# A five-engine, hand-synchronised software pipeline for four stacked residual GNN layers with layer norm, 32 graphs

A Trainium2 kernel in raw Bass, reviewed for correctness before it was run.

## The reference

~~~python
import numpy as np
import jax
import jax.numpy as jnp
def _softmax(x, axis=-1):
    return jax.nn.softmax(x, axis=axis)
def _gelu(x):
    return jax.nn.gelu(x, approximate=True)
def _silu(x):
    return jax.nn.silu(x)
def _sigmoid(x):
    return jax.nn.sigmoid(x)
def _layernorm(x, axis=-1, eps=1e-05):
    m = jnp.mean(x, axis=axis, keepdims=True)
    v = jnp.var(x, axis=axis, keepdims=True)
    return (x - m) / jnp.sqrt(v + eps)
def _scatter_add(tgt, idx, src, axis=0):
    return tgt.at[idx].add(src)
def _segment_sum(src, seg, n):
    return jax.ops.segment_sum(src, seg, n)
kernel_name = 'mk_adj_resnorm_d4_adj_r2_e26872'
def setup_inputs(seed: int=0):
    np.random.seed(seed)
    _w = jnp.asarray
    def _rec_inputs():
        import jax
        import jax.numpy as jnp
        _gk = jax.random.key(seed)
        x = 7.22e-05 + 1 * jax.random.normal(jax.random.fold_in(_gk, 1), (32, 256, 256), jnp.float32)
        _a = jax.random.bernoulli(jax.random.fold_in(_gk, 2), 0.015625, (32, 256, 256))
        _a = jnp.logical_or(_a, jnp.swapaxes(_a, -1, -2))
        _a = jnp.logical_or(_a, jnp.eye(256, dtype=bool))
        _af = _a.astype(jnp.float32)
        _af = _af * jax.random.uniform(jax.random.fold_in(_gk, 3), (32, 256, 256), jnp.float32, 0.05, 1)
        adj = _af
        return (x, adj)
    x, adj = _rec_inputs()
    def _L0_gnn_setup():
        import jax, jax.numpy as jnp
        import numpy as np
        B, N, D_IN, D_OUT = (4, 2048, 256, 256)
        key = jax.random.key(seed)
        k1, k2, k3, k4 = jax.random.split(key, 4)
        x = jax.random.normal(k1, (B, N, D_IN), dtype=jnp.float32)
        A_shape = jax.random.uniform(k2, (B, N, N), dtype=jnp.float32)
        w = jax.random.normal(k3, (D_IN, D_OUT), dtype=jnp.float32)
        a = jax.random.normal(k4, (D_OUT,), dtype=jnp.float32)
        return {'x': x, 'A_shape': A_shape, 'w': w, 'a': a}
    _L0_gnn_all = _L0_gnn_setup()
    _L0_gnn_in = {k: v for k, v in _L0_gnn_all.items() if k in ('w', 'a')}
    del _L0_gnn_all
    def _L1_gnn_setup():
        import jax, jax.numpy as jnp
        import numpy as np
        B, N, F_IN, F_HID, F_OUT = (32, 512, 256, 256, 256)
        def _gcn_layer(x, adj, W, b):
            support = jnp.einsum('bnf,fh->bnh', x, W)
            return jnp.einsum('bnm,bmh->bnh', adj, support) + b
        key = jax.random.key(seed)
        ks = jax.random.split(key, 8)
        def xavier(k, fan_in, fan_out):
            bound = float(np.sqrt(6.0 / (fan_in + fan_out)))
            return jax.random.uniform(k, (fan_in, fan_out), jnp.float32, -bound, bound)
        return {'batch_graph': jax.random.normal(ks[0], (B, N, F_IN), jnp.float32), 'adj': jax.random.uniform(ks[1], (B, N, N), jnp.float32), 'W1': xavier(ks[2], F_IN, F_HID), 'b1': jnp.zeros((F_HID,), jnp.float32), 'W2': xavier(ks[3], F_HID, F_HID), 'b2': jnp.zeros((F_HID,), jnp.float32), 'W3': xavier(ks[4], F_HID, F_OUT), 'b3': jnp.zeros((F_OUT,), jnp.float32)}
    _L1_gnn_all = _L1_gnn_setup()
    _L1_gnn_in = {k: v for k, v in _L1_gnn_all.items() if k in ('W1', 'b1', 'W2', 'b2', 'W3', 'b3')}
    del _L1_gnn_all
    def _L2_gnn_setup():
        import jax, jax.numpy as jnp
        import numpy as np
        B, N, DIN, DOUT = (8, 1024, 256, 256)
        EDGE_P = 0.01
        def _gcn_norm(adj):
            A = (adj != 0).astype(adj.dtype)
            eye = jnp.eye(A.shape[-1], dtype=A.dtype)
            A = jnp.maximum(A, eye)
            deg = A.sum(axis=-1)
            dinv = jnp.where(deg > 0, jax.lax.rsqrt(deg), 0.0)
            return dinv[..., :, None] * A * dinv[..., None, :]
        key = jax.random.key(seed)
        k1, k2, k3, k4 = jax.random.split(key, 4)
        inputs = jax.random.normal(k1, (B, N, DIN), dtype=jnp.float32)
        adj = (jax.random.uniform(k2, (B, N, N)) < EDGE_P).astype(jnp.float32)
        W = jax.random.normal(k3, (DIN, DOUT), dtype=jnp.float32) / np.sqrt(DIN)
        b = jax.random.normal(k4, (DOUT,), dtype=jnp.float32) * 0.01
        return {'inputs': inputs, 'adj': adj, 'W': W, 'b': b}
    _L2_gnn_all = _L2_gnn_setup()
    _L2_gnn_in = {k: v for k, v in _L2_gnn_all.items() if k in ('W', 'b')}
    del _L2_gnn_all
    def _L3_gnn_setup():
        import jax, jax.numpy as jnp
        import numpy as np
        EPS = 1e-06
        key = jax.random.key(seed)
        k1, k2, k3 = jax.random.split(key, 3)
        B, N, F, O = (8, 2048, 256, 256)
        x = jax.random.normal(k1, (B, N, F), dtype=jnp.float32)
        adj = jax.random.uniform(k2, (B, N, N), dtype=jnp.float32)
        W = jax.random.normal(k3, (O, 2 * F), dtype=jnp.float32) * (1.0 / np.sqrt(2 * F))
        return {'x': x, 'adj': adj, 'W': W}
    _L3_gnn_all = _L3_gnn_setup()
    _L3_gnn_in = {k: v for k, v in _L3_gnn_all.items() if k in ('W',)}
    del _L3_gnn_all
    return {'x': x, 'adj': adj, 'L0_gnn_w': _L0_gnn_in['w'], 'L0_gnn_a': _L0_gnn_in['a'], 'L1_gnn_W1': _L1_gnn_in['W1'], 'L1_gnn_b1': _L1_gnn_in['b1'], 'L1_gnn_W2': _L1_gnn_in['W2'], 'L1_gnn_b2': _L1_gnn_in['b2'], 'L1_gnn_W3': _L1_gnn_in['W3'], 'L1_gnn_b3': _L1_gnn_in['b3'], 'L2_gnn_W': _L2_gnn_in['W'], 'L2_gnn_b': _L2_gnn_in['b'], 'L3_gnn_W': _L3_gnn_in['W']}
def reference(x, adj, L0_gnn_w, L0_gnn_a, L1_gnn_W1, L1_gnn_b1, L1_gnn_W2, L1_gnn_b2, L1_gnn_W3, L1_gnn_b3, L2_gnn_W, L2_gnn_b, L3_gnn_W):
    import jax
    import jax.numpy as jnp
    def _L0_gnn_ref(x, A_shape, w, a):
        import jax, jax.numpy as jnp
        import numpy as np
        B, N, D_IN, D_OUT = (4, 2048, 256, 256)
        y = x @ w
        s = y @ a
        A = s[..., :, None] + s[..., None, :]
        A = jnp.tanh(A / 8.0) * 8.0
        A = jnp.where(A >= 0, A, 0.1 * A)
        A = jnp.exp(A) * A_shape
        A = A / jnp.sum(A, axis=-1, keepdims=True)
        A = A * jnp.sum(A_shape, axis=-1, keepdims=True)
        out = A @ x @ w
        return out
    def _L1_gnn_ref(batch_graph, adj, W1, b1, W2, b2, W3, b3):
        import jax, jax.numpy as jnp
        import numpy as np
        B, N, F_IN, F_HID, F_OUT = (32, 512, 256, 256, 256)
        def _gcn_layer(x, adj, W, b):
            support = jnp.einsum('bnf,fh->bnh', x, W)
            return jnp.einsum('bnm,bmh->bnh', adj, support) + b
        x = jax.nn.relu(_gcn_layer(batch_graph, adj, W1, b1))
        x = jax.nn.relu(_gcn_layer(x, adj, W2, b2))
        out = _gcn_layer(x, adj, W3, b3)
        return out
    def _L2_gnn_ref(inputs, adj, W, b):
        import jax, jax.numpy as jnp
        import numpy as np
        B, N, DIN, DOUT = (8, 1024, 256, 256)
        EDGE_P = 0.01
        def _gcn_norm(adj):
            A = (adj != 0).astype(adj.dtype)
            eye = jnp.eye(A.shape[-1], dtype=A.dtype)
            A = jnp.maximum(A, eye)
            deg = A.sum(axis=-1)
            dinv = jnp.where(deg > 0, jax.lax.rsqrt(deg), 0.0)
            return dinv[..., :, None] * A * dinv[..., None, :]
        norm = _gcn_norm(adj)
        h = jnp.einsum('bnf,fo->bno', inputs, W)
        agg = jnp.einsum('bnm,bmo->bno', norm, h)
        return jnp.tanh(agg + b)
    def _L3_gnn_ref(x, adj, W):
        import jax, jax.numpy as jnp
        import numpy as np
        EPS = 1e-06
        deg = jnp.sum(adj, axis=-1, keepdims=True)
        agg = jnp.einsum('bij,bjf->bif', adj, x) / jnp.maximum(deg, EPS)
        cat = jnp.concatenate([x, agg], axis=2)
        out = jnp.einsum('bnf,of->bno', cat, W)
        return jax.nn.relu(out)
    x = _layernorm(x + _L0_gnn_ref(x, adj, L0_gnn_w, L0_gnn_a), axis=-1)
    x = _layernorm(x + _L1_gnn_ref(x, adj, L1_gnn_W1, L1_gnn_b1, L1_gnn_W2, L1_gnn_b2, L1_gnn_W3, L1_gnn_b3), axis=-1)
    x = _layernorm(x + _L2_gnn_ref(x, adj, L2_gnn_W, L2_gnn_b), axis=-1)
    x = _layernorm(x + _L3_gnn_ref(x, adj, L3_gnn_W), axis=-1)
    return x
_drawn_inputs = setup_inputs
def setup_inputs(seed=0):
    import zlib
    import numpy as np
    out = dict(_drawn_inputs(seed))
    spreads = {'L1_gnn_b1': (0.0, 0.1), 'L1_gnn_b2': (0.0, 0.48), 'L1_gnn_b3': (0.0, 0.8)}
    factors = {'L2_gnn_b': 8.0}
    for name, (base, spread) in spreads.items():
        noise = np.random.default_rng([zlib.crc32(name.encode()), seed]).standard_normal(out[name].shape)
        drawn = base * np.exp(spread * noise) if base else spread * noise
        out[name] = jnp.asarray(drawn.astype(out[name].dtype))
    for name, factor in factors.items():
        out[name] = (out[name] * factor).astype(out[name].dtype)
    return out
~~~

## The kernel

A first version; none has passed the check yet.

The kernel runs four graph layers, each followed by a residual add and layer norm. Five graphs are in flight at different stages, and every engine runs one fixed order of stages per step. Products use a float32r high/low split in three passes to stay close to fp32. Counting semaphores, one increment per graph, order the engines. A four-step prologue, a loop over quads and a four-step epilogue share one step function.

~~~python
from contextlib import ExitStack
import concourse.bass as bass
from concourse import mybir
P = 128
F32 = mybir.dt.float32
F32R = mybir.dt.float32r
ALU = mybir.AluOpType
ACT = mybir.ActivationFunctionType
LN_EPS = 1e-5
DEG_EPS = 1e-6
RING = 4
def exists(g):
    return not isinstance(g, int) or g >= 0
def resnorm_gnn_stack(nc, x, adj, w0, a0, w1, b1, w2, b2, w3, b3, wg, bg, wc, out):
    G, N, F = x.shape
    NT = N // P
    assert NT == 2 and F == N
    QUADS = G // RING
    with ExitStack() as ctx:
        def sb(name, shape, dt=F32):
            return ctx.enter_context(nc.sbuf_tensor(name, [P, *shape], dt))
        def split(name, width=F):
            return sb(name + "_hi", [NT, width], F32R), sb(name + "_lo", [NT, width], F32R)
        def sem(name):
            return ctx.enter_context(nc.semaphore(name))
        eye = sb("eye", [NT, N])
        ident = eye[:, 0, 0:P]
        ones = sb("ones", [2])
        ones_r = sb("ones_r", [2], F32R)
        zero2 = sb("zero2", [NT])
        eps2 = sb("eps2", [NT])
        minus_half2 = sb("minus_half2", [NT])
        wait_pad = sb("wait_pad", [1])
        w0_raw = sb("w0_raw", [NT, F + 2])
        wa_col = sb("wa_col", [NT])
        raws = {n: sb(n + "_raw", [NT, F]) for n in ("w1", "w2", "w3", "wg")}
        wc_raw = sb("wc_raw", [NT, 2 * F])
        junk = sb("junk", [F])
        a_rows = sb("a_rows", [F])
        b3_rows = sb("b3_rows", [NT, F])
        bg_rows = sb("bg_rows", [NT, F])
        b1_col = sb("b1_col", [NT])
        b2_col = sb("b2_col", [NT])
        W0 = split("w0", F + 2)
        W1, W2, W3, WG = split("w1"), split("w2"), split("w3"), split("wg")
        WS, WN = split("w_self"), split("w_neigh")
        x_in = [sb(f"x_in{k}", [NT, F]) for k in range(RING)]
        adj_in = [sb(f"adj_in{k}", [NT, N]) for k in range(RING)]
        adjT = [split(f"adjT{k}", N) for k in range(RING)]
        linkT = [sb(f"linkT{k}", [NT, N], F32R) for k in range(RING)]
        rowsum = [sb(f"rowsum{k}", [NT]) for k in range(RING)]
        inv_deg = [sb(f"inv_deg{k}", [NT]) for k in range(RING)]
        adjT_full = [sb(f"adjT_full{k}", [NT, N]) for k in range(2)]
        xT, x1T, x2T, x3T = split("xT"), split("x1T"), split("x2T"), split("x3T")
        y = sb("y_hi", [NT, F + 2], F32R), sb("y_lo", [NT, F], F32R)
        s_col = sb("s_col", [NT])
        gate = sb("gate", [NT, N])
        gate_leaky = sb("gate_leaky", [NT, N])
        unused = sb("unused", [NT, N])
        eT_full = sb("eT_full", [NT, N])
        eT = split("eT", N)
        inv_esum = sb("inv_esum", [NT])
        ratio = sb("ratio", [NT])
        sup1, sup2, sup3 = split("sup1"), split("sup2"), split("sup3")
        h1T_full, h2T_full = sb("h1T_full", [NT, N]), sb("h2T_full", [NT, N])
        h1T, h2T = split("h1T", N), split("h2T", N)
        deg = sb("deg", [NT])
        dinv = [sb(f"dinv{k}", [NT]) for k in range(2)]
        msg = split("msg")
        agg = sb("agg", [NT, F])
        z = split("z")
        u_self = sb("u_self", [NT, F])
        pre_relu = sb("pre_relu", [NT, F])
        deg_floor = sb("deg_floor", [NT])
        res = [sb(f"res{n}", [NT, F]) for n in range(4)]
        x1 = sb("x1", [NT, F])
        x1_b3 = [sb(f"x1_b3_{k}", [NT, F]) for k in range(2)]
        x2 = [sb(f"x2_{k}", [NT, F]) for k in range(2)]
        x3 = [sb(f"x3_{k}", [NT, F]) for k in range(2)]
        x4 = [sb(f"x4_{k}", [NT, F]) for k in range(2)]
        stats = [sb(f"stats{n}", [NT, 6]) for n in range(4)]
        mean_var = [sb(f"mean_var{n}", [NT, 2]) for n in range(4)]
        var_eps = [sb(f"var_eps{n}", [NT]) for n in range(4)]
        neg_mean = [sb(f"neg_mean{n}", [NT]) for n in range(4)]
        rstd = [sb(f"rstd{n}", [NT]) for n in range(4)]
        shift = [sb(f"shift{n}", [NT]) for n in range(4)]
        BANK = 512
        psX = ctx.enter_context(nc.psum_tensor("psX", [P, 2, BANK], F32))
        psB = ctx.enter_context(nc.psum_tensor("psB", [P, 2, BANK], F32))
        psA, psC, psD, psU = (ctx.enter_context(nc.psum_tensor(n, [P, NT, F], F32)) for n in ("psA", "psC", "psD", "psU"))
        s_bcast = psX[:, 0, 0:N]
        in_sem = [sem(f"loaded{k}") for k in range(RING)]
        out_sem = [sem(f"stored{k}") for k in range(2)]
        w_sem, consts_sem, setup_w_sem, setup_hi_sem, setup_lo_sem, setup_pe_sem, wa_sem = (
            sem(n) for n in ("weights_loaded", "consts_ready", "w0_widened", "weights_hi", "weights_lo",
                             "wc_turned", "wa_ready"))
        eye_sem = sem("eye_cleared")
        (xT_mm, adjT_mm, y_mm, s_mm, Ay_mm, x1T_mm, sup1_mm, h1_mm, sup2_mm, h2_mm, sup3_mm, o3_mm, deg_mm,
         x2T_mm, msg_mm, agg_mm, x3T_mm, z_mm, u_mm, v_mm) = (sem(n) for n in (
            "xT_mm", "adjT_mm", "y_mm", "s_mm", "Ay_mm", "x1T_mm", "sup1_mm", "h1_mm", "sup2_mm", "h2_mm",
            "sup3_mm", "o3_mm", "deg_mm", "x2T_mm", "msg_mm", "agg_mm", "x3T_mm", "z_mm", "u_mm", "v_mm"))
        (xT_hi, adjT_ok, rowsum_ok, y_hi, gate_tanh, gate_ok, x1_ok, x1T_hi, sup1_hi, h1_full,
         sup2_hi, h2_full, sup3_hi, x2_ok, x2T_hi, msg_hi, agg_tanh, x3_ok, x3T_hi, z_hi, u_ok, x4_ok) = (
            sem(n) for n in ("xT_hi", "adjT_ok", "rowsum_ok", "y_hi", "gate_tanh", "gate_ok",
                             "x1_ok", "x1T_hi", "sup1_hi", "h1_full", "sup2_hi", "h2_full", "sup3_hi", "x2_ok",
                             "x2T_hi", "msg_hi", "agg_tanh", "x3_ok", "x3T_hi", "z_hi", "u_ok", "x4_ok"))
        (xT_lo, link_ok, adj_hi, gate_leaky_ok, s_ok, e_full, e_hi, esum_ok, ratio_ok, x1T_lo, sup1_lo, h1_hi, sup2_lo,
         h2_hi, sup3_lo, deg_ok, x2T_lo, msg_lo, agg_scaled, x3T_lo, z_lo, floor_ok, inv_deg_ok, v_ok) = (
            sem(n) for n in ("xT_lo", "link_ok", "adj_hi", "gate_leaky_ok", "s_ok", "e_full", "e_hi", "esum_ok", "ratio_ok",
                             "x1T_lo", "sup1_lo", "h1_hi", "sup2_lo", "h2_hi", "sup3_lo", "deg_ok", "x2T_lo",
                             "msg_lo", "agg_scaled", "x3T_lo", "z_lo", "floor_ok", "inv_deg_ok", "v_ok"))
        res_ok = [sem(f"res_ok{n}") for n in range(4)]
        stats_ok = [sem(f"stats_ok{n}") for n in range(4)]
        mv_ok = [sem(f"mean_var_ok{n}") for n in range(4)]
        adj_lo, e_lo, h1_lo, h2_lo, x1_b3_ok, dinv_ok = (
            sem(n) for n in ("adj_lo", "e_lo", "h1_lo", "h2_lo", "x1_b3_ok", "dinv_ok"))
        var_ok = [sem(f"var_ok{n}") for n in range(4)]
        rstd_ok = [sem(f"rstd_ok{n}") for n in range(4)]
        shift_ok = [sem(f"shift_ok{n}") for n in range(4)]
        N_WLOADS = 12
        N_CONSTS = 8
        block = ctx.enter_context(nc.Block())
        def steps(eng, step):
            for k in range(RING):
                step(k, 0, k)
            with eng.Fori(1, QUADS) as q:
                for k in range(RING):
                    step(q * RING + k, q, k)
            for k in range(RING):
                step(G + k, QUADS, k)
        def live(g):
            return not isinstance(g, int) or 0 <= g < G
        @block.sync
        def _(sp):
            def load(q, k):
                sp.dma_start(x_in[k][:], x_q[q, k]).then_inc(in_sem[k], 16)
                sp.dma_start(adj_in[k][:], adj_q[q, k]).then_inc(in_sem[k], 16)
            x_q = x.rearrange("(q k) (t p) f -> q k p t f", k=RING, p=P)
            adj_q = adj.rearrange("(q k) (t p) f -> q k p t f", k=RING, p=P)
            def rows(v):
                return v.rearrange("(a f) -> a f", a=1).broadcast_to([P, F])
            def cols(v):
                return v.rearrange("(t p) -> p t", p=P)
            load(0, 0)
            sp.dma_start(w0_raw[:, :, 0:F], w0.rearrange("(t p) h -> p t h", p=P)).then_inc(w_sem, 16)
            sp.dma_start(a_rows[:], rows(a0)).then_inc(w_sem, 16)
            for n, w in (("w1", w1), ("w2", w2), ("w3", w3), ("wg", wg)):
                sp.dma_start(raws[n][:], w.rearrange("(t p) h -> p t h", p=P)).then_inc(w_sem, 16)
            sp.dma_start(wc_raw[:], wc.rearrange("(t p) f -> p t f", p=P)).then_inc(w_sem, 16)
            with nc.allow_non_contiguous_dma(reason="two short columns, once"):
                sp.dma_start(b1_col[:], cols(b1)).then_inc(w_sem, 16)
                sp.dma_start(b2_col[:], cols(b2)).then_inc(w_sem, 16)
            sp.dma_start(b3_rows[:, 0, :], rows(b3)).then_inc(w_sem, 16)
            sp.dma_start(b3_rows[:, 1, :], rows(b3)).then_inc(w_sem, 16)
            sp.dma_start(bg_rows[:, 0, :], rows(bg)).then_inc(w_sem, 16)
            sp.dma_start(bg_rows[:, 1, :], rows(bg)).then_inc(w_sem, 16)
            for k in range(1, RING):
                load(0, k)
            with sp.Fori(1, QUADS) as q:
                for k in range(RING):
                    g = q * RING + k - RING
                    sp.wait_ge(adjT_mm, g + 1)
                    sp.wait_ge(rowsum_ok, g + 1)
                    sp.wait_ge(res_ok[0], g + 1)
                    load(q, k)
        @block.tensor
        def _(pe):
            def turn(dst, src, done):
                for rt in range(NT):
                    for ct in range(NT):
                        mm = pe.transpose(dst[:, ct, rt * P:(rt + 1) * P], src[:, rt, ct * P:(ct + 1) * P], ident)
                mm.then_inc(done, 1)
            def product(dst, left, right, done, widths=(F, F)):
                passes = [(l, r) for l in range(len(left)) for r in range(len(right)) if l + r < 2]
                for rt in range(NT):
                    n = 0
                    for ct in range(NT):
                        for l, r in passes:
                            w = widths[r]
                            mm = pe.matmul(dst[:, rt, 0:w], left[l][:, ct, rt * P:(rt + 1) * P],
                                           right[r][:, ct, 0:w], start=(n == 0), stop=(n == NT * len(passes) - 1),
                                           skip_group_check=True)
                            n += 1
                mm.then_inc(done, 1)
            def step(t, q, k):
                if live(t):
                    g, slot = t, k
                    pe.wait_ge(in_sem[slot], 32 * q + 32)
                    if exists(g - 1):
                        pe.wait_ge(gate_tanh, g)
                    turn(psX[:, 0, :].rearrange("p (t n) -> p t n", t=NT), x_in[slot], xT_mm)
                    if exists(g - 4):
                        pe.wait_ge(x2T_lo, g - 3)
                    turn(psA, adj_in[slot], adjT_mm)
                if live(t - 4):
                    g = t - 4
                    if live(g + 1):
                        pe.wait_ge(deg_ok, g + 2)
                    product(psU, x3T, WS, u_mm)
                if live(t - 3):
                    g = t - 3
                    pe.wait_ge(x2_ok, g + 1)
                    if live(g + 3):
                        pe.wait_ge(adjT_ok, g + 4)
                    turn(psA, x2[(k + 1) % 2], x2T_mm)
                if live(t - 2):
                    g = t - 2
                    pe.wait_ge(sup2_lo, g + 1)
                    product(psC, sup2, adjT[(k + 2) % RING], h2_mm)
                if live(t - 3):
                    g = t - 3
                    pe.wait_ge(x2T_lo, g + 1)
                    if exists(g - 1):
                        pe.wait_ge(z_lo, g)
                    product(psD, x2T, WG, msg_mm)
                if live(t - 1):
                    g = t - 1
                    pe.wait_ge(x1_ok, g + 1)
                    turn(psB[:, 0, :].rearrange("p (t n) -> p t n", t=NT), x1, x1T_mm)
                if live(t):
                    g = t
                    pe.wait_ge(xT_lo, g + 1)
                    product(psX, xT, W0, y_mm, (F + 2, F + 2))
                if live(t - 1):
                    g = t - 1
                    pe.wait_ge(x1T_lo, g + 1)
                    product(psB[:, 1, :].rearrange("p (t n) -> p t n", t=NT), x1T, W1, sup1_mm)
                if live(t - 3):
                    g = t - 3
                    pe.wait_ge(msg_lo, g + 1)
                    product(psD, (linkT[(k + 1) % RING],), msg, agg_mm)
                if live(t):
                    g = t
                    pe.wait_ge(s_ok, g + 1)
                    for rt in range(NT):
                        mm = pe.transpose(s_bcast[:, rt * P:(rt + 1) * P],
                                          s_col[:, rt:rt + 1].broadcast_to([P, P]), ident)
                    mm.then_inc(s_mm, 1)
                if live(t - 2):
                    g = t - 2
                    pe.wait_ge(h2_hi, g + 1)
                    pe.wait_ge(h2_lo, g + 1)
                    product(psC, h2T, W3, sup3_mm)
                if live(t - 4):
                    g = t - 4
                    pe.wait_ge(z_lo, g + 1)
                    pe.wait_ge(u_ok, g + 1)
                    product(psU, adjT[k], z, v_mm)
                if live(t - 1):
                    g = t - 1
                    pe.wait_ge(sup1_lo, g + 1)
                    pe.wait_ge(adj_hi, g + 1)
                    pe.wait_ge(adj_lo, g + 1)
                    product(psB[:, 0, :].rearrange("p (t n) -> p t n", t=NT), sup1, adjT[(k + 3) % RING], h1_mm)
                if live(t - 2):
                    g = t - 2
                    pe.wait_ge(sup3_lo, g + 1)
                    product(psC, adjT[(k + 2) % RING], sup3, o3_mm)
                if live(t):
                    g = t
                    pe.wait_ge(e_hi, g + 1)
                    pe.wait_ge(e_lo, g + 1)
                    if exists(g - 1):
                        pe.wait_ge(h1_full, g)
                    product(psB, eT, y, Ay_mm, (F + 2, F))
                if live(t - 2):
                    g = t - 2
                    pe.wait_ge(link_ok, g + 1)
                    if exists(g - 2):
                        pe.wait_ge(v_ok, g - 1)
                    for rt in range(NT):
                        for ct in range(NT):
                            mm = pe.matmul(psU[:, rt, 0:2], linkT[(k + 2) % RING][:, ct, rt * P:(rt + 1) * P],
                                           ones_r[:], start=(ct == 0), stop=(ct == NT - 1), skip_group_check=True)
                    mm.then_inc(deg_mm, 1)
                if live(t - 3):
                    g = t - 3
                    pe.wait_ge(x3_ok, g + 1)
                    turn(psD, x3[(k + 1) % 2], x3T_mm)
                if live(t - 1):
                    g = t - 1
                    pe.wait_ge(h1_hi, g + 1)
                    pe.wait_ge(h1_lo, g + 1)
                    if exists(g - 1):
                        pe.wait_ge(res_ok[1], g)
                    product(psC, h1T, W2, sup2_mm)
                if live(t - 3):
                    g = t - 3
                    pe.wait_ge(x3T_lo, g + 1)
                    product(psD, x3T, WN, z_mm)
            pe.wait_ge(w_sem, 16 * (N_WLOADS + 1))
            pe.wait_ge(consts_sem, N_CONSTS)
            turn(psC, wc_raw[:, :, 0:F], setup_pe_sem)
            turn(psD, wc_raw[:, :, F:2 * F], setup_pe_sem)
            pe.wait_ge(setup_lo_sem, 7)
            steps(pe, step)
        @block.scalar
        def _(act):
            def copy(dst, src, done):
                act.activation(dst, src, ACT.Identity).then_inc(done, 1)
            def apply_norm(n, dst, g, done):
                act.wait_ge(shift_ok[n], g + 1)
                for rt in range(NT):
                    ins = act.activation(dst[:, rt, :], res[n][:, rt, :], ACT.Identity, bias=shift[n][:, rt:rt + 1],
                                         scale=rstd[n][:, rt:rt + 1])
                ins.then_inc(done, 1)
            def step(t, q, k):
                if live(t):
                    g = t
                    act.wait_ge(xT_mm, g + 1)
                    copy(xT[0][:], psX[:, 0, :].rearrange("p (t n) -> p t n", t=NT), xT_hi)
                    act.wait_ge(adjT_mm, g + 1)
                    if exists(g - 2):
                        act.wait_ge(adj_lo, g - 1)
                    copy(adjT_full[k % 2][:], psA[:], adjT_ok)
                if live(t - 4):
                    g = t - 4
                    act.wait_ge(z_mm, g + 1)
                    copy(z[0][:], psD[:], z_hi)
                if live(t - 1):
                    apply_norm(0, x1, t - 1, x1_ok)
                if live(t - 4):
                    g = t - 4
                    act.wait_ge(u_mm, g + 1)
                    copy(u_self[:], psU[:], u_ok)
                if live(t - 3):
                    g = t - 3
                    act.wait_ge(x2T_mm, g + 1)
                    copy(x2T[0][:], psA[:], x2T_hi)
                if live(t - 2):
                    g = t - 2
                    act.wait_ge(h2_mm, g + 1)
                    for ht in range(NT):
                        ins = act.activation(h2T_full[:, ht, :], psC[:, ht, :], ACT.Relu, bias=b2_col[:, ht:ht + 1])
                    ins.then_inc(h2_full, 1)
                if live(t):
                    g = t
                    act.wait_ge(in_sem[k], 32 * q + 32)
                    if exists(g - 4):
                        act.wait_ge(inv_deg_ok, g - 3)
                    for rt in range(NT):
                        ins = act.activation(unused[:, rt, :], adj_in[k][:, rt, :], ACT.Identity,
                                             accum_out=rowsum[k][:, rt:rt + 1])
                    ins.then_inc(rowsum_ok, 1)
                if live(t - 3):
                    g = t - 3
                    act.wait_ge(msg_mm, g + 1)
                    act.wait_ge(dinv_ok, g + 1)
                    for rt in range(NT):
                        ins = act.activation(msg[0][:, rt, :], psD[:, rt, :], ACT.Identity,
                                             scale=dinv[(k + 1) % 2][:, rt:rt + 1])
                    ins.then_inc(msg_hi, 1)
                if live(t - 1):
                    g = t - 1
                    act.wait_ge(x1T_mm, g + 1)
                    copy(x1T[0][:], psB[:, 0, :].rearrange("p (t n) -> p t n", t=NT), x1T_hi)
                if live(t):
                    g = t
                    act.wait_ge(y_mm, g + 1)
                    copy(y[0][:, :, 0:F], psX[:, :, 0:F], y_hi)
                if live(t - 1):
                    g = t - 1
                    act.wait_ge(sup1_mm, g + 1)
                    copy(sup1[0][:], psB[:, 1, :].rearrange("p (t n) -> p t n", t=NT), sup1_hi)
                if live(t):
                    g = t
                    act.wait_ge(s_mm, g + 1)
                    for rt in range(NT):
                        ins = act.activation(gate[:, rt, :], s_bcast, ACT.Tanh, bias=s_col[:, rt:rt + 1])
                    ins.then_inc(gate_tanh, 1)
                if live(t - 3):
                    g = t - 3
                    act.wait_ge(agg_scaled, g + 1)
                    act.activation(agg[:], agg[:], ACT.Tanh).then_inc(agg_tanh, 1)
                if live(t):
                    g = t
                    act.wait_ge(gate_leaky_ok, g + 1)
                    act.activation(gate[:], gate_leaky[:], ACT.Exp, scale=8.0).then_inc(gate_ok, 1)
                if live(t - 2):
                    g = t - 2
                    act.wait_ge(sup3_mm, g + 1)
                    copy(sup3[0][:], psC[:], sup3_hi)
                if live(t - 1):
                    g = t - 1
                    act.wait_ge(h1_mm, g + 1)
                    for ht in range(NT):
                        ins = act.activation(h1T_full[:, ht, :], psB[:, 0, ht * N:(ht + 1) * N], ACT.Relu,
                                             bias=b1_col[:, ht:ht + 1])
                    ins.then_inc(h1_full, 1)
                if live(t - 3):
                    apply_norm(2, x3[(k + 1) % 2], t - 3, x3_ok)
                if live(t - 4):
                    g = t - 4
                    if exists(g - 2):
                        act.wait_ge(out_sem[k % 2], 8 * (g + 2) - 16 - 8 * (k % 2))
                    apply_norm(3, x4[k % 2], g, x4_ok)
                if live(t - 3):
                    g = t - 3
                    act.wait_ge(x3T_mm, g + 1)
                    copy(x3T[0][:], psD[:], x3T_hi)
                if live(t - 2):
                    apply_norm(1, x2[k % 2], t - 2, x2_ok)
                if live(t - 1):
                    g = t - 1
                    act.wait_ge(sup2_mm, g + 1)
                    copy(sup2[0][:], psC[:], sup2_hi)
                if live(t - 4):
                    g = t - 4
                    act.wait_ge(x4_ok, g + 1)
                    act.dma_start(out_q[q - 1, k], x4[k % 2][:]).then_inc(out_sem[k % 2], 16)
            out_q = out.rearrange("(q k) (t p) f -> q k p t f", k=RING, p=P)
            act.wait_ge(setup_w_sem, 1)
            copy(W0[0][:], w0_raw[:], setup_hi_sem)
            for n, w in (("w1", W1), ("w2", W2), ("w3", W3), ("wg", WG)):
                copy(w[0][:], raws[n][:], setup_hi_sem)
            act.wait_ge(setup_pe_sem, 2)
            copy(WS[0][:], psC[:], setup_hi_sem)
            copy(WN[0][:], psD[:], setup_hi_sem)
            steps(act, step)
            for s in out_sem:
                act.wait_ge(s, 16 * G // 2)
        @block.vector
        def _(dve):
            def rest(dst, full, hi, done):
                dve.tensor_tensor(dst, full, hi.bitcast(F32), ALU.subtract).then_inc(done, 1)
            def norm_stats(n, g):
                dve.wait_ge(res_ok[n], g + 1)
                for rt in range(NT):
                    ins = dve.bn_stats(stats[n][:, rt, :], res[n][:, rt, :])
                ins.then_inc(stats_ok[n], 1)
            def norm_mean_var(n, g):
                dve.wait_ge(stats_ok[n], g + 1)
                dve.memset(wait_pad[:], 0.0)
                for rt in range(NT):
                    ins = dve.bn_aggr(mean_var[n][:, rt, :], stats[n][:, rt, :])
                ins.then_inc(mv_ok[n], 1)
            def step(t, q, k):
                if live(t):
                    g = t
                    dve.wait_ge(xT_hi, g + 1)
                    rest(xT[1][:], psX[:, 0, :].rearrange("p (t n) -> p t n", t=NT), xT[0][:], xT_lo)
                if live(t - 4):
                    g = t - 4
                    dve.wait_ge(z_hi, g + 1)
                    rest(z[1][:], psD[:], z[0][:], z_lo)
                if live(t):
                    g = t
                    dve.wait_ge(adjT_ok, g + 1)
                    dve.scalar_tensor_tensor(out=linkT[k][:], in0=adjT_full[k % 2][:], scalar=0.0, in1=eye[:],
                                             op0=ALU.not_equal, op1=ALU.max).then_inc(link_ok, 1)
                if live(t - 1):
                    g = t - 1
                    dve.wait_ge(rowsum_ok, g + 1)
                    dve.tensor_scalar(deg_floor[:], rowsum[(k + 3) % RING][:], DEG_EPS, None,
                                      ALU.max).then_inc(floor_ok, 1)
                if live(t - 3):
                    g = t - 3
                    dve.wait_ge(x2T_hi, g + 1)
                    rest(x2T[1][:], psA[:], x2T[0][:], x2T_lo)
                if live(t - 1):
                    g = t - 1
                    dve.wait_ge(floor_ok, g + 1)
                    dve.reciprocal(inv_deg[(k + 3) % RING][:], deg_floor[:]).then_inc(inv_deg_ok, 1)
                if live(t - 2):
                    g = t - 2
                    dve.wait_ge(h2_full, g + 1)
                    dve.tensor_copy(h2T[0][:], h2T_full[:]).then_inc(h2_hi, 1)
                if live(t - 3):
                    g = t - 3
                    dve.wait_ge(msg_hi, g + 1)
                    for rt in range(NT):
                        ins = dve.scalar_tensor_tensor(
                            out=msg[1][:, rt, :], in0=psD[:, rt, :], scalar=dinv[(k + 1) % 2][:, rt:rt + 1],
                            in1=msg[0][:, rt, :].bitcast(F32), op0=ALU.mult, op1=ALU.subtract)
                    ins.then_inc(msg_lo, 1)
                if live(t - 1):
                    g = t - 1
                    dve.wait_ge(x1T_hi, g + 1)
                    rest(x1T[1][:], psB[:, 0, :].rearrange("p (t n) -> p t n", t=NT), x1T[0][:], x1T_lo)
                if live(t):
                    g = t
                    dve.wait_ge(y_hi, g + 1)
                    dve.tensor_scalar(s_col[:].rearrange("p (t c) -> p t c", c=1), psX[:, :, F:F + 1], 0.125, None,
                                      ALU.mult)
                    dve.tensor_tensor(y[1][:], psX[:, :, 0:F], y[0][:, :, 0:F].bitcast(F32),
                                      ALU.subtract).then_inc(s_ok, 1)
                if live(t - 1):
                    g = t - 1
                    dve.wait_ge(sup1_hi, g + 1)
                    rest(sup1[1][:], psB[:, 1, :].rearrange("p (t n) -> p t n", t=NT), sup1[0][:], sup1_lo)
                if live(t - 3):
                    g = t - 3
                    dve.wait_ge(agg_mm, g + 1)
                    for rt in range(NT):
                        ins = dve.scalar_tensor_tensor(
                            out=agg[:, rt, :], in0=psD[:, rt, :], scalar=dinv[(k + 1) % 2][:, rt:rt + 1],
                            in1=bg_rows[:, rt, :], op0=ALU.mult, op1=ALU.add)
                    ins.then_inc(agg_scaled, 1)
                if live(t):
                    g = t
                    dve.wait_ge(gate_tanh, g + 1)
                    dve.scalar_tensor_tensor(out=gate_leaky[:], in0=gate[:], scalar=0.1, in1=gate[:],
                                             op0=ALU.mult, op1=ALU.max).then_inc(gate_leaky_ok, 1)
                if live(t - 2):
                    g = t - 2
                    dve.wait_ge(sup3_hi, g + 1)
                    rest(sup3[1][:], psC[:], sup3[0][:], sup3_lo)
                if live(t):
                    g = t
                    dve.wait_ge(gate_ok, g + 1)
                    dve.tensor_tensor(eT_full[:], gate[:], adjT_full[k % 2][:], ALU.mult).then_inc(e_full, 1)
                    dve.wait_ge(e_full, g + 1)
                    dve.tensor_copy(eT[0][:], eT_full[:]).then_inc(e_hi, 1)
                if live(t - 3):
                    norm_stats(2, t - 3)
                if live(t - 4):
                    g = t - 4
                    dve.wait_ge(v_mm, g + 1)
                    dve.wait_ge(u_ok, g + 1)
                    for rt in range(NT):
                        ins = dve.scalar_tensor_tensor(
                            out=pre_relu[:, rt, :], in0=psU[:, rt, :], scalar=inv_deg[k][:, rt:rt + 1],
                            in1=u_self[:, rt, :], op0=ALU.mult, op1=ALU.add)
                    ins.then_inc(v_ok, 1)
                if live(t - 3):
                    norm_mean_var(2, t - 3)
                if live(t - 4):
                    g = t - 4
                    dve.wait_ge(v_ok, g + 1)
                    dve.scalar_tensor_tensor(out=res[3][:], in0=pre_relu[:], scalar=0.0, in1=x3[k % 2][:],
                                             op0=ALU.max, op1=ALU.add).then_inc(res_ok[3], 1)
                if live(t - 1):
                    g = t - 1
                    dve.wait_ge(h1_full, g + 1)
                    dve.tensor_copy(h1T[0][:], h1T_full[:]).then_inc(h1_hi, 1)
                if live(t - 4):
                    norm_stats(3, t - 4)
                if live(t):
                    g = t
                    dve.tensor_copy(adjT[k][0][:], adjT_full[k % 2][:]).then_inc(adj_hi, 1)
                if live(t - 4):
                    norm_mean_var(3, t - 4)
                if live(t - 2):
                    g = t - 2
                    dve.wait_ge(o3_mm, g + 1)
                    dve.wait_ge(x1_b3_ok, g + 1)
                    dve.tensor_tensor(res[1][:], psC[:], x1_b3[k % 2][:], ALU.add).then_inc(res_ok[1], 1)
                    norm_stats(1, g)
                if live(t):
                    g = t
                    dve.wait_ge(Ay_mm, g + 1)
                    dve.reciprocal(inv_esum[:].rearrange("p (t c) -> p t c", c=1),
                                   psB[:, :, F:F + 1]).then_inc(esum_ok, 1)
                if live(t - 2):
                    g = t - 2
                    norm_mean_var(1, g)
                if live(t):
                    g = t
                    dve.wait_ge(esum_ok, g + 1)
                    dve.tensor_tensor(ratio[:], inv_esum[:], rowsum[k][:], ALU.mult).then_inc(ratio_ok, 1)
                if live(t - 2):
                    g = t - 2
                    dve.wait_ge(deg_mm, g + 1)
                    dve.tensor_copy(deg[:].rearrange("p (t c) -> p t c", c=1), psU[:, :, 0:1]).then_inc(deg_ok, 1)
                if live(t):
                    g = t
                    dve.wait_ge(ratio_ok, g + 1)
                    for rt in range(NT):
                        ins = dve.scalar_tensor_tensor(
                            out=res[0][:, rt, :], in0=psB[:, rt, 0:F], scalar=ratio[:, rt:rt + 1],
                            in1=x_in[k][:, rt, :], op0=ALU.mult, op1=ALU.add)
                    ins.then_inc(res_ok[0], 1)
                if live(t - 3):
                    g = t - 3
                    dve.wait_ge(x3T_hi, g + 1)
                    rest(x3T[1][:], psD[:], x3T[0][:], x3T_lo)
                if live(t):
                    norm_stats(0, t)
                if live(t - 1):
                    g = t - 1
                    dve.wait_ge(sup2_hi, g + 1)
                    rest(sup2[1][:], psC[:], sup2[0][:], sup2_lo)
                if live(t):
                    norm_mean_var(0, t)
            dve.memset(ones[:], 1.0).then_inc(consts_sem, 1)
            dve.memset(zero2[:], 0.0).then_inc(consts_sem, 1)
            dve.memset(eps2[:], LN_EPS).then_inc(consts_sem, 1)
            dve.memset(minus_half2[:], -0.5).then_inc(consts_sem, 1)
            dve.wait_ge(consts_sem, 5)
            dve.tensor_copy(ones_r[:], ones[:]).then_inc(consts_sem, 1)
            for rt in range(NT):
                dve.tensor_copy(y[0][:, rt, F:F + 2], ones[:]).then_inc(consts_sem, 1)
            dve.wait_ge(w_sem, 16 * (N_WLOADS + 1))
            for ct in range(NT):
                if ct:
                    dve.wait_ge(wa_sem, ct)
                dve.tensor_tensor_reduce(junk[:], w0_raw[:, ct, 0:F], a_rows[:], 1.0, 0.0, ALU.mult, ALU.add,
                                         wa_col[:, ct:ct + 1]).then_inc(wa_sem, 1)
            dve.wait_ge(wa_sem, NT)
            for c in range(2):
                ins = dve.tensor_copy(w0_raw[:, :, F + c:F + c + 1], wa_col[:].rearrange("p (t c) -> p t c", c=1))
            ins.then_inc(setup_w_sem, 1)
            dve.wait_ge(setup_w_sem, 1)
            for n, (w, full) in enumerate(((W0, w0_raw), (W1, raws["w1"]), (W2, raws["w2"]), (W3, raws["w3"]),
                                           (WG, raws["wg"]), (WS, psC), (WN, psD))):
                dve.wait_ge(setup_hi_sem, n + 1)
                rest(w[1][:], full[:], w[0][:], setup_lo_sem)
            steps(dve, step)
        @block.gpsimd
        def _(pool):
            def norm_scale(n, g):
                pool.wait_ge(mv_ok[n], g + 1)
                pool.tensor_tensor(var_eps[n][:], mean_var[n][:, :, 1], eps2[:], ALU.add)
                pool.tensor_tensor(neg_mean[n][:], zero2[:], mean_var[n][:, :, 0],
                                   ALU.subtract).then_inc(var_ok[n], 1)
                pool.wait_ge(var_ok[n], g + 1)
                if exists(g - 1):
                    pool.wait_ge(applied[n], g)
                pool.tensor_tensor(rstd[n][:], var_eps[n][:], minus_half2[:], ALU.pow).then_inc(rstd_ok[n], 1)
                pool.wait_ge(rstd_ok[n], g + 1)
                pool.tensor_tensor(shift[n][:], neg_mean[n][:], rstd[n][:], ALU.mult).then_inc(shift_ok[n], 1)
            applied = [x1_ok, x2_ok, x3_ok, x4_ok]
            def rest(dst, full, hi, done):
                pool.tensor_tensor(dst, full, hi.bitcast(F32), ALU.subtract).then_inc(done, 1)
            def step(t, q, k):
                if live(t - 1):
                    g = t - 1
                    pool.wait_ge(adj_hi, g + 1)
                    rest(adjT[(k + 3) % RING][1][:], adjT_full[(k + 1) % 2][:], adjT[(k + 3) % RING][0][:], adj_lo)
                    pool.wait_ge(x1_ok, g + 1)
                    if exists(g - 2):
                        pool.wait_ge(res_ok[1], g - 1)
                    pool.tensor_tensor(x1_b3[(k + 1) % 2][:], x1[:], b3_rows[:], ALU.add).then_inc(x1_b3_ok, 1)
                if live(t - 2):
                    g = t - 2
                    pool.wait_ge(h2_hi, g + 1)
                    rest(h2T[1][:], h2T_full[:], h2T[0][:], h2_lo)
                if live(t - 3):
                    g = t - 3
                    pool.wait_ge(agg_tanh, g + 1)
                    pool.tensor_tensor(res[2][:], agg[:], x2[(k + 1) % 2][:], ALU.add).then_inc(res_ok[2], 1)
                if live(t):
                    g = t
                    pool.wait_ge(e_hi, g + 1)
                    rest(eT[1][:], eT_full[:], eT[0][:], e_lo)
                if live(t - 3):
                    norm_scale(2, t - 3)
                if live(t - 1):
                    g = t - 1
                    pool.wait_ge(h1_hi, g + 1)
                    rest(h1T[1][:], h1T_full[:], h1T[0][:], h1_lo)
                if live(t - 4):
                    norm_scale(3, t - 4)
                if live(t - 2):
                    g = t - 2
                    norm_scale(1, g)
                    pool.wait_ge(deg_ok, g + 1)
                    pool.tensor_tensor(dinv[k % 2][:], deg[:], minus_half2[:], ALU.pow).then_inc(dinv_ok, 1)
                if live(t):
                    norm_scale(0, t)
            pool.memset(eye[:], 0.0).then_inc(eye_sem, 1)
            pool.wait_ge(eye_sem, 1)
            pool.affine_select(out=eye[:], in_=eye[:], compare_op=ALU.not_equal, fill=1.0, base=0,
                               pattern=[[P, NT], [-1, N]], channel_multiplier=1).then_inc(consts_sem, 1)
            pool.wait_ge(consts_sem, N_CONSTS)
            steps(pool, step)
_INS = ['x', 'adj', 'L0_gnn_w', 'L0_gnn_a', 'L1_gnn_W1', 'L1_gnn_b1', 'L1_gnn_W2', 'L1_gnn_b2', 'L1_gnn_W3',
        'L1_gnn_b3', 'L2_gnn_W', 'L2_gnn_b', 'L3_gnn_W']
def kernel(**inputs):
    import numpy as _np
    import concourse.bacc as _bacc
    from concourse import mybir as _mybir
    from concourse.bass_utils import run_bass_kernel_spmd as _run
    nc = _bacc.Bacc("TRN2", target_bir_lowering=False, num_devices=1)
    arrays, args = {}, []
    for name in _INS:
        a = _np.ascontiguousarray(inputs[name])
        arrays[f"in_{name}_dram"] = a
        args.append(nc.dram_tensor(f"in_{name}_dram", a.shape, _mybir.dt.from_np(a.dtype), kind="ExternalInput").ap())
    args.append(nc.dram_tensor("out_0_dram", inputs['x'].shape, _mybir.dt.float32, kind="ExternalOutput").ap())
    resnorm_gnn_stack(nc, *args)
    r = _run(nc, [arrays], core_ids=[0])
    return r.results[0]["out_0_dram"]
~~~

## The check

The check is the build for the chip, then a run in the instruction-level simulator with its race detector on. The run must end, and the outputs must be finite and agree with the reference within bounds. The ways it can end:

A. it passes
B. a data race: two accesses to the same memory (SBUF, PSUM or DRAM) that nothing orders, a PSUM bank conflict among them
C. a semaphore race: a wait that different increments can meet, or an increment or clear that is not ordered with a wait and can change what the wait sees
D. deadlock or hang: instructions wait on each other for ever, whether the build finds the cycle, the simulator stops, or the run times out
E. NaN or inf turns up in an output or on the way
F. wrong values: finite, but they differ from the reference by more than the check allows
G. a read of memory that was never written or still holds another tile's data, or an access out of bounds
H. the build refuses the kernel: no space, an operand or instruction that the hardware rules do not allow, or a check of the builder such as low-precision accumulation
I. the chip stops the program with an error

## The review, before the run

**Setup counts.** Thirteen weight DMAs add 208 to `w_sem`, and the waits ask for `16 * (N_WLOADS + 1)` = 208. `consts_sem` receives 4 memsets, 1 `ones_r`, 2 `y` copies and 1 `affine_select`, which is 8. DVE's wait for 5 can only be met by its own four increments plus Pool's one. `setup_hi_sem` and `setup_lo_sem` both reach 7. Each out semaphore ends at 16 stores × 16 = 256.

**Space.** SBUF adds up to about 192 KiB per partition. The Trainium skill's SBUF page gives about 208 KiB usable. PSUM is exactly eight banks: psX 2, psB 2, and psA, psC, psD, psU one each. About 110 semaphores are used.

**PSUM hand-offs at step t.**
- psX: xT(t) waits `gate_tanh` for t-1. y waits `xT_lo`. The s broadcast waits `s_ok`, which follows both readers of y.
- psA: adjT(t) waits `x2T_lo, g - 3` (graph t-4). x2T(t-3) waits `adjT_ok, g + 4` (graph t). For t<4 the first wait is absent, but `gate_tanh` of t-1 comes after that graph's psA copy in ACT order.
- psB: x1T is behind `x1_ok`, which depends on `res_ok[0]`. h1 is behind `sup1_lo`. Ay is behind `h1_full`.
- psC runs h2, sup3, o3, sup2, guarded by `sup2_lo`, `h2_hi`, `sup3_lo` and `res_ok[1]`.
- psD runs msg, agg, x3T, z, guarded by `z_lo`, `msg_lo`, `x3_ok` and `x3T_lo`.
- psU runs u, v, deg, guarded by `deg_ok, g + 2`, `u_ok` and `v_ok, g - 1`.

ACT and DVE reads of one product are serial through the `_hi` semaphores. No DVE instruction takes two PSUM tensors, which the Trainium skill's PSUM page forbids.

**Least trusted place.** psU at the edges deserves the least trust.
- At t=35, u(31) has no wait because `live(g + 1)` is false. The last psU user is v(30), read by the `pre_relu` instruction. PE's preceding z(31) waited `x3T_lo` ≥ 32. DVE issues that increment after its own `wait_ge(v_ok, 31)`, so the order holds.
- At t=3, deg(1) skips its `v_ok` wait. PE has already waited `xT_lo` ≥ 4, and that follows the copy of deg(0) in DVE order.

**SBUF reuse.**
- `adjT[k]` is rewritten at step t while v(t-4) reads it. DVE waits `v_mm` before `tensor_copy(adjT[k][0]...)`, and Pool's low half waits `adj_hi`.
- `linkT[k]` follows the previous step's `agg_mm` wait.
- `adjT_full` waits `adj_lo, g - 1`, which is after linkT, eT and adj_hi of that graph.
- `rowsum[k]` waits `inv_deg_ok, g - 3`. The ratio reads it without its own wait, but `gate_ok` comes after rowsum in ACT order.
- `deg` is rewritten after `msg_hi`, which needs `dinv_ok`.
- `x_in` and `adj_in` reload after the PE, ACT and DVE readers.
- `x4` waits 8g - 8(k%2): 0, 0, 16, 16, and so on. That is exactly the earlier stores of that slot.
- `mean_var`, `rstd` and `shift` are held by `applied[n]` or by the chain through the applied norm.

**Same-engine reads after writes.** `eT_full`, `deg_floor`, `pre_relu`, the stats, `inv_esum` and `ratio` each have an explicit wait. Several producers signal only on a later instruction of the same engine (`s_col`, `var_eps`, the `rt` loops). This relies on in-order completion, which the detector must also accept.

**Deadlock.** The 19 PE, 22 ACT, 33 DVE and 9 Pool stages were walked in order. Every wait points to a previous step, or to a stage already reachable in the same step. Loop values that begin below range become waits for 0.

**Algebra and layouts.**
- eT[m,n] is gate·adj[n,m], and the two ones columns give the row sum.
- h1T and h2T come out transposed, so bias is per partition.
- linkT is (adj≠0) max eye.
- The last layer uses adj·(x3·WN)/deg, which equals the reference.
- The low y pass is 256 wide inside a 258-wide group whose first matmul covers all columns.

**Numerics.** Three float32r passes drop only low×low. `deg` is at least 1 and every variance has eps added, so the powers are safe. Every PSUM region read was written.

**Open doubts.** The builder's acceptance of float32r outputs from Pool, `pow` on Pool and a step-0 transposed operand cannot be closed from the code. Neither can the tightness of the bounds.

A 0.60, B 0.11, C 0.03, D 0.04, E 0.02, F 0.07, G 0.02, H 0.10, I 0.01

Forecast: A

## The result

The version passed the check.

## Why

No earlier try and no run with a part left out is shown. The pass fixes the result. The reasons below come from the code, and the slips named are not run.

**psU across its three users.** Within a step the order is u, v, deg.
- u waits `pe.wait_ge(deg_ok, g + 2)`, so the previous step's deg column has been read.
- v waits `u_ok`, so ACT has copied u out.
- deg waits `pe.wait_ge(v_ok, g - 1)`. With g = t-2 that is graph t-4, whose v was written earlier in the same step.

Two edges that have an earlier user lose a wait. At t=3, deg(1) has none, but PE has already passed `xT_lo` ≥ 4, which DVE signals after its copy of deg(0). At t=35, u(31) has none, but PE's z(31) waited for `x3T_lo` ≥ 32. DVE reaches that increment only after `dve.wait_ge(v_ok, g + 1)` for graph 30. The same chain also backs the `deg_ok` guard at the other steps: PE's z(t-4) in the previous step waited `x3T_lo`, which DVE signals after its copy of deg(t-3). Asking for `deg_ok, g + 1` would leave u resting on that chain alone.

**Two accumulation groups in one bank.** psA, psC, psD, psU, half 1 of psB for sup1 and half 0 of psB for h1 hold both row tiles in 2 KiB. The Trainium skill's page on PSUM says that a group's first matmul clears the written bits of the whole bank on its quadrants, not the data. In `product` the loop `for rt in range(NT):` is outermost, so one group closes before the next one starts. With `ct` outside and `rt` inside, the second start would clear the first group's bits. The first group's next matmul would then overwrite its partial sum, giving finite wrong values.

**The 258-column group.** In `product(psB, eT, y, Ay_mm, (F + 2, F))` the first pass is high by high, 258 wide, so `start` covers every column. The 256-wide low pass only adds to columns already started. The copy into `y[0][:, :, 0:F]` leaves the ones columns from setup intact, so column F stays the row sum.

**adjT_full, two slots.** ACT rewrites slot `k % 2` after `act.wait_ge(adj_lo, g - 1)`, which is graph g-2. Pool produces `adj_lo` after `adj_hi`, and DVE signals `adj_hi` after its link and eT reads. A wait of `g - 2` would no longer name the right graph, but a second chain also holds the slot: PE waits `adj_lo` before h1 of graph g-2, and ACT has waited for that graph's `h1_mm` in the previous step.

**adjT[k], four slots.** At step t, v(t-4) still reads the slot. DVE's `dve.wait_ge(v_mm, g + 1)` stands before `dve.tensor_copy(adjT[k][0][:], ...)` in the same step. Moving the copy above that wait would race with PE.

**Normalisation.** `rstd` and `shift` are held by `pool.wait_ge(applied[n], g)`. For layer 0, `res[0]` and `mean_var[0]` are held by a longer chain: Ay(t) waits `h1_full` of graph t-1, and ACT reaches that after `x1_ok` of t-1.

**DMA counts.** The 13 weight loads give 208, the value waited for. The two loads of a slot are awaited together at `32 * q + 32`, and the slot's next pair is issued only after its readers. For x4 the wait is 8g - 8(k%2). For g=4, k=0 it is 32, the two earlier stores of slot 0.

The pass does not show how much numerical margin remains, nor which guards another chain already covers. Completion order within an engine is relied on where a signal sits on a later instruction, as with `s_col` behind `s_ok`. The detector accepted it; the pass does not prove it as a general rule.

## On a chip

No chip run is shown. By the Trainium skill's page on PSUM, two engines in one bank and quadrant at once raise an error on silicon. The code orders such accesses by semaphores, but the simulator pass does not measure the chip's timing, or its accuracy for Exp, Tanh, float32r products and Pool's `pow`.

## The review in hindsight

The forecast was right. The deciding step was to work each PSUM bank's sequence of owners with graph numbers, including the steps where a guard drops out. The review chose psU as the weakest place and closed both gaps with named lines: "PE's preceding z(31) waited `x3T_lo` ≥ 32" for the last u, and `xT_lo` ≥ 4 for deg(1). Exact sums for `w_sem`, `consts_sem` and the x4 wait closed the count suspicions.

Its remaining doubts were operand rules and tolerance, which the code alone could not settle. The pass shows that the builder accepted float32r outputs from Pool, `pow` on Pool and the broadcast transpose operand, and that the error stayed within bounds.

Two points were thinner than they looked. The review did not say why two accumulation groups may share a bank; the `rt`-outer loop in `product` answers that. It also put `mean_var` under `applied[n]` "or by the chain" without writing the chain out. Neither affected the verdict.

## What to carry to other kernels

In a hand-synchronised pipeline, list the users of each PSUM bank in order and put graph numbers into every guard, above all at the first and last steps where a guard is skipped. Where another engine has used the bank before, look for another wait, already passed by the same engine, that implies the skipped guard.

Where several accumulation groups that each use `start` share a bank and quadrant, check that one group closes before the next one starts. For DMA semaphores, compare the wait with the full total of every transfer issued on that semaphore so far.
